# A change to a kernel

A Trainium2 kernel in raw Bass. Each change is traced through the code before it is run; then its result is given, and at the end why.

## The inputs

From the reference program:

~~~python
kernel_name = 'mk_decoder_preln_d1_seqx_r4_b2ba00'
~~~

The reference program's inputs, by name, type and shape:

~~~text
x: float32 [8, 256, 512]
ctx_2048: float32 [8, 256, 512]
mask_Bx1x2048_fk1: float32 [8, 1, 512]
L0_attn_Wq: float32 [2048, 512]
L0_attn_Wk: float32 [2048, 512]
L0_attn_Wv: float32 [2048, 512]
L0_attn_Wg: float32 [2048, 512]
L0_attn_Wo: float32 [512, 2048]
L0_attn_Ws1: float32 [16, 512]
L0_attn_Ws2: float32 [1024, 16]
L0_attn_bs2: float32 [1024]
L0_attn_g_norm_weight: float32 [128]
L0_xattn_Wq: float32 [256, 256]
L0_xattn_bq: float32 [256]
L0_xattn_Wk: float32 [256, 256]
L0_xattn_bk: float32 [256]
L0_xattn_Wv: float32 [256, 256]
L0_xattn_bv: float32 [256]
L0_ffn_weight1: bfloat16 [1408, 512]
L0_ffn_weight2: bfloat16 [1408, 512]
L0_ffn_weight3: bfloat16 [512, 1408]
~~~

## The kernel

This version passes the check below. Parts that the changes do not touch are left out, as marked.

~~~python
from contextlib import ExitStack
import numpy as np
import concourse.bass as bass
from concourse import mybir
F32 = mybir.dt.float32
F32R = mybir.dt.float32r
BF16 = mybir.dt.bfloat16
ALU = mybir.AluOpType
ACT = mybir.ActivationFunctionType
AX_X = mybir.AxisListType.X
B, T, D = 8, 256, 512
N_TOK = B * T
H, DK, M = 16, 128, 64
RANK = 16
P = 128
C = D // P
# ... lines 17 to 21 left out
HTILES = HT // P
# ... lines 23 to 27 left out
NFLAT = FF * D // P
BLK = 64
SBLK = 64
NBLK = FF * D // BLK
# ... lines 32 to 34 left out
XH, XD = 16, 16
# ... lines 36 to 52 left out
def after(eng, sem, value):
    if not (isinstance(value, int) and value <= 0):
        eng.wait_ge(sem, value)
class Scope(ExitStack):
# ... lines 57 to 60 left out
    def sb(self, name, shape, dt=F32):
        return self.enter_context(self.nc.sbuf_tensor(f"{self.tag}_{name}", shape, dt))
    def banks(self, name, n=1):
        return self.enter_context(self.nc.psum_tensor(f"{self.tag}_{name}", [P, n, 512], F32))
    def sems(self, names):
        self.used = [self.enter_context(self.nc.semaphore(f"{self.tag}_{n}")) for n in names.split()]
        return self.used
# ... lines 68 to 73 left out
def self_attention(nc, half, x_in, wqk, wvg, wo, gnorm, ws1, ws2, bs2, tables, masks, ident_in, x1_out):
    with Scope(nc, f"a{half}") as s:
        sb, banks = s.sb, s.banks
        acc = sb("acc", [P, HTILES, D])
        xh = sb("xh", [P, C, HT], F32R)
        xl = sb("xl", [P, C, HT], F32R)
        xn = sb("xn", [P, 2, D])
        stats = sb("stats", [P, 2, 6])
        mv = sb("mv", [P, HTILES, 2])
# ... lines 83 to 89 stand in the diff
        wvg_h, wvg_l = sb("wvg_h", [P, C, 512], F32R), sb("wvg_l", [P, C, 512], F32R)
        wo_h, wo_l = sb("wo_h", [P, 2, D], F32R), sb("wo_l", [P, 2, D], F32R)
        gn = sb("gn", [P, 1])
        ws1r = sb("ws1r", [P, C, RANK])
        ws1_h, ws1_l = sb("ws1_h", [P, C, RANK], F32R), sb("ws1_l", [P, C, RANK], F32R)
        ws2x = sb("ws2x", [32 + RANK + 1, 2 * M])
        s1x = sb("s1x", [32 + RANK + 1, UT])
        rope = sb("rope", [P, 2, 256])
        mask = sb("mask", [P, 2, 384])
        tri = sb("tri", [P, 2, P])
        ident = sb("ident", [P, P])
# ... lines 101 to 116 left out
        ps = banks("ps")
        paw = banks("paw", 2)
        pok = banks("pok")
        po = banks("po", 2)
        (const_in, x_loaded, ws2_in, qk_in, vg_in, wo_in, qk_split, vg_split, wo_split, w_hi, wo_scaled,
         stats_done, var_eps, rstd_done, xn_done, xn_trans, xh_done, xl_done,
         ws1_hi, ws1_done, s1_ready, s1_copied, filled,
         s_ready, clipped, es_done, cum_ready, ln_done, enz_done,
         qk_ready, roped_m, q_read, roped, vg_ready, v_done, g_exp, g_copied, g_one, g_ln, gs_sig, gs_done,
# ... lines 126 to 132 stand in the diff
            "s_ready clipped es_done cum_ready ln_done enz_done "
            "qk_ready roped_m q_read roped vg_ready v_done g_exp g_copied g_one g_ln gs_sig gs_done "
# ... lines 135 to 141 stand in the diff
            unit(0, 0, 0)
            with fori(0, GROUPS - 1) as g:
                unit(UNITS * g + 1, g, 1)
                unit(UNITS * g + 2, g + 1, 0)
            unit(LAST, GROUPS - 1, 1)
            core(LAST, 1)
        block = s.enter_context(nc.Block())
        @block.sync
        def _(sp):
            sp.dma_start(acc[:, 0:4, :], x_in[half, :, 0:4, :]).then_inc(x_loaded, 16)
            sp.dma_start(acc[:, 4:8, :], x_in[half, :, 4:8, :]).then_inc(x_loaded, 16)
            sp.dma_start(ident[:], ident_in).then_inc(const_in, 16)
# ... lines 154 to 157 left out
            sp.dma_start(gn[:], gnorm).then_inc(const_in, 16)
            def load_weights(g):
# ... lines 160 to 166 left out
                sp.dma_start(vg_raw[:], wvg[bass.ds(g, 1)].rearrange("g p c n -> p (g c) n")).then_inc(vg_in, 16)
                after(sp, wo_split, g)
                sp.dma_start(wo_raw[:], wo[bass.ds(g, 1)].rearrange("g p c n -> p (g c) n")).then_inc(wo_in, 16)
            load_weights(0)
            with sp.Fori(1, GROUPS) as g:
                load_weights(g)
            for tt in range(HTILES):
                sp.wait_ge(added, 4 * (UNITS * (GROUPS - 1) + tt // 4) + tt % 4 + 1)
                sp.dma_start(x1_out[half, :, tt, :], acc[:, tt, :]).then_inc(out_done, 16)
# ... lines 176 to 182 stand in the diff
            for i in range(HTILES):
                act.wait_ge(xn_trans, i + 1)
                nc.scalar.activation(xh[:, :, i * P:(i + 1) * P],
                                     pj[:, i % 2, :].rearrange("p (c t) -> p c t", c=C), ACT.Copy).then_inc(xh_done, 1)
            def high_qk(g):
                act.wait_ge(qk_in, 16 * (g + 1))
                after(act, qk_ready, 4 * UNITS * g)
                nc.scalar.activation(wqk_h[:], qk_raw[:], ACT.Copy).then_inc(w_hi, 1)
            def high_vg(g):
# ... lines 192 to 194 left out
            def high_wo(g):
                act.wait_ge(wo_scaled, g + 1)
                after(act, y_ready, 4 * UNITS * g)
                nc.scalar.activation(wo_h[:], wo_raw[:], ACT.Copy).then_inc(w_hi, 1)
            def gate(n, p, tt):
                u = 4 * n + tt
                act.wait_ge(vg_ready, u + 1)
                if not isinstance(n, int) or n >= 2:
                    act.wait_ge(ogT_ready, 2 * n - 2)
# ... lines 204 to 206 left out
                nc.scalar.activation(sig[:, tt % 2, :], pj[:, tt % 2, 256:512], ACT.Exp, scale=-1.0).then_inc(g_exp, 1)
# ... lines 208 to 227 left out
            def core_4(m, pm):
                for h in range(2):
                    act.wait_ge(ogT_ready, 2 * m + h + 1)
                    after(act, y_ready, 4 * m)
                    nc.scalar.activation(ogh[:, h, :], po[:, h, :], ACT.Copy).then_inc(ogh_done, 1)
# ... lines 233 to 262 left out
                    core_4(n - 1, 1 - p)
            def core(m, pm):
                core_1(m, pm)
                core_2(m, pm)
                core_3(m, pm)
                core_4(m, pm)
            high_qk(0)
            units(act.Fori, unit, core)
        @block.gpsimd
# ... lines 272 to 279 stand in the diff
                pool.wait_ge(var_eps, i + 1)
                nc.gpsimd.tensor_tensor(rstd[:, i:i + 1], vare[:, i:i + 1], half_neg[:, 0:1], ALU.pow).then_inc(rstd_done, 1)
            def rope_add(n, j):
                dst = (qr, kr)[j // 2]
                pool.wait_ge(roped_m, 3 * (4 * n + j) + 3)
                after(pool, a_ready, 4 * n)
                nc.gpsimd.tensor_tensor(dst[:, j % 2, :], rm1[:], rm2[:], ALU.add).then_inc(roped, 1)
            def low_qk(g):
                pool.wait_ge(w_hi, 3 * g + 1)
                nc.gpsimd.tensor_tensor(wqk_l[:], qk_raw[:], wqk_h[:].bitcast(F32), ALU.subtract).then_inc(qk_split, 1)
            def low_vg(g):
# ... lines 291 to 305 stand in the diff
                pool.wait_ge(gs_sig, u + 1)
                pool.wait_ge(g_copied, u + 1)
                nc.gpsimd.tensor_tensor(gs[:, p, tt, :], gs[:, p, tt, :], sig[:, tt % 2, :], ALU.mult).then_inc(gs_done, 1)
            def core_1(m, pm):
                pool.wait_ge(ok_max, m + 1)
                after(pool, qve_done, m)
                after(pool, qvT_ready, m)
                nc.gpsimd.tensor_tensor(prob[:].rearrange("p t h m -> p (t h) m"), okn[:].rearrange("p t h m -> p (t h) m"),
                                        okmax[:].rearrange("p (a o) -> p a o", o=1).to_broadcast([P, 8, M]),
# ... lines 315 to 317 left out
                nc.gpsimd.tensor_tensor(okn[:].rearrange("p t h m -> p t (h m)"), prob[:].rearrange("p t h m -> p t (h m)"),
                                        enz[:, pm], ALU.mult).then_inc(prob_enz, 1)
                pool.wait_ge(prob_enz, m + 1)
                pool.wait_ge(prob_inv, m + 1)
                nc.gpsimd.tensor_tensor(prob[:].rearrange("p t h m -> p (t h) m"), okn[:].rearrange("p t h m -> p (t h) m"),
                                        okinv[:].rearrange("p (a o) -> p a o", o=1).to_broadcast([P, 8, M]),
                                        ALU.mult).then_inc(qve_done, 1)
            def core_3(m, pm):
                for b in range(2):
# ... lines 327 to 333 left out
                    nc.gpsimd.tensor_tensor(view, view,
                                            ors[:, 4 * b:4 * b + 4].rearrange("p (a o) -> p a o", o=1).to_broadcast([P, 4, P]),
                                            ALU.mult).then_inc(og_done, 1)
# ... lines 337 to 371 left out
        def _(dve):
            for i in range(HTILES):
                if i in (0, 4):
                    dve.wait_ge(x_loaded, 32)
                nc.vector.bn_stats(stats[:, i % 2, :], acc[:, i, :]).then_inc(stats_done, 1)
                dve.wait_ge(stats_done, 2 * i + 1)
                nc.vector.bn_aggr(mv[:, i, :], stats[:, i % 2, :]).then_inc(stats_done, 1)
                dve.wait_ge(stats_done, 2 * i + 2)
                nc.vector.tensor_scalar(vare[:, i:i + 1], mv[:, i, 1:2], EPS, None, ALU.add).then_inc(var_eps, 1)
            for i in range(HTILES):
                dve.wait_ge(rstd_done, i + 1)
                after(dve, xn_trans, i - 1)
                nc.vector.tensor_scalar(xn[:, i % 2, :], acc[:, i, :], mv[:, i, 0:1], rstd[:, i:i + 1],
                                        ALU.subtract, ALU.mult).then_inc(xn_done, 1)
                if i >= 1:
                    low_x(dve, i - 1)
# ... lines 388 to 394 stand in the diff
                if not isinstance(n, int) or n >= 2:
                    dve.wait_ge(esT_ready, n - 1)
                nc.vector.tensor_scalar(es[:, p], ps[:, 0, :].rearrange("p (t m) -> p t m", t=4), CLAMP, -CLAMP,
                                        ALU.min, ALU.max).then_inc(clipped, 1)
            def rotate(n, j):
                u = 4 * n + j
                dve.wait_ge(qk_ready, u + 1)
                after(dve, roped, u)
                pb = pj[:, j % 2, :].rearrange("p (b t) -> p b t", b=2)
                def table(i, lo, hi):
                    return rope[lo:hi, i:i + 1, :].to_broadcast([hi - lo, 2, 256])
                nc.vector.tensor_tensor(rm1[:].rearrange("p (b t) -> p b t", b=2), pb, table(0, 0, P),
                                        ALU.mult).then_inc(roped_m, 1)
                m2 = rm2[:].rearrange("p (b t) -> p b t", b=2)
                nc.vector.tensor_tensor(m2[0:64], pb[64:128], table(1, 0, 64), ALU.mult).then_inc(roped_m, 1)
                nc.vector.tensor_tensor(m2[64:128], pb[0:64], table(1, 64, 128), ALU.mult).then_inc(roped_m, 1)
            def a_evac(m, i):
                dve.wait_ge(a_ready, 4 * m + i + 1)
                after(dve, o_ready, 2 * m)
                nc.vector.tensor_tensor(aw[:, i, :], paw[:, i % 2, 0:384], mask[:, 0, :], ALU.mult).then_inc(a_masked, 1)
            def ok_chain(m, pm):
# ... lines 416 to 418 left out
                nc.vector.tensor_tensor(okn[:].rearrange("p t h m -> p t (h m)"),
                                        pok[:, 0, :].rearrange("p (t m) -> p t m", t=4), enz[:, pm],
                                        ALU.mult).then_inc(ok_scaled, 1)
# ... lines 422 to 428 left out
            def w2_evac(m, i):
                dve.wait_ge(w2_ready, 4 * m + i + 1)
                nc.vector.tensor_tensor(aw[:, i, :], paw[:, i % 2, 0:384], mask[:, 1, :], ALU.mult).then_inc(w2_masked, 1)
            def norm(m, pm):
                for b in range(2):
# ... lines 434 to 439 left out
                    nc.vector.tensor_scalar(ms[:, 4 * b:4 * b + 4], ms[:, 4 * b:4 * b + 4], 1.0 / DK, EPS,
                                            ALU.mult, ALU.add).then_inc(ms_eps, 1)
                    dve.wait_ge(gs_done, 4 * m + 2 * b + 2)
                    view = gs[:, pm, 2 * b:2 * b + 2, :]
                    nc.vector.tensor_tensor(view, po[:, b, :].rearrange("p (t n) -> p t n", t=2), view,
                                            ALU.mult).then_inc(og_mul, 1)
            def og_low(m):
                for h in range(2):
                    dve.wait_ge(ogh_done, 2 * m + h + 1)
                    nc.vector.tensor_tensor(ogl[:, h, :], po[:, h, :], ogh[:, h, :].bitcast(F32),
                                            ALU.subtract).then_inc(ogl_done, 1)
            def add_out(m, pm):
                for tt in range(4):
                    dve.wait_ge(y_ready, 4 * m + tt + 1)
                    a = acc[:, 4 * pm + tt, :]
                    nc.vector.tensor_tensor(a, po[:, tt % 2, :], a, ALU.add).then_inc(added, 1)
# ... lines 456 to 488 left out
        def _(pe):
            mm = nc.tensor.matmul
            pe.wait_ge(const_in, N_CONST)
            for i in range(HTILES):
                pe.wait_ge(xn_done, i + 1)
                after(pe, xl_done, i - 1)
                for c in range(C):
                    last = nc.tensor.transpose(pj[:, i % 2, c * P:(c + 1) * P], xn[:, i % 2, c * P:(c + 1) * P], ident[:])
# ... lines 497 to 525 left out
            def project_qk(n, g, p, j):
                if j == 0:
                    pe.wait_ge(qk_split, g + 1)
                if j < 2:
                    after(pe, v_done, 4 * (n - 1) + 3 + j)
                    after(pe, g_copied, 4 * (n - 1) + 3 + j)
                    after(pe, g_exp, 4 * (n - 1) + 3 + j)
# ... lines 533 to 541 left out
            def project_vg(n, g, p, tt):
# ... lines 543 to 546 left out
                else:
                    pe.wait_ge(g_exp, 4 * n + tt - 1)
# ... lines 549 to 581 left out
            def transposes(m, pm):
                pe.wait_ge(ln_done, m + 2) if not (isinstance(m, int) and m == LAST) else pe.wait_ge(ln_done, m + 1)
                for tt in range(4):
                    last = nc.tensor.transpose(ps[:, 0, tt * P:(tt + 1) * P], es[:, pm, tt, :], ident[:])
                last.then_inc(esT_ready, 1)
                pe.wait_ge(qve_done, m + 1)
                for tt in range(4):
                    last = nc.tensor.transpose(pok[:, 0, tt * P:(tt + 1) * P],
                                               prob[:, tt].rearrange("p h m -> p (h m)"), ident[:])
# ... lines 591 to 604 left out
            def outputs(m, pm, b):
                after(pe, added, 4 * m)
# ... lines 607 to 614 left out
            def out_transposes(m, pm):
                pe.wait_ge(og_done, 2 * m + 2)
                for h in range(2):
                    for tt in range(4):
                        last = nc.tensor.transpose(po[:, h, tt * P:(tt + 1) * P], gs[:, pm, tt, h * P:(h + 1) * P], ident[:])
                    last.then_inc(ogT_ready, 1)
            def project_out(m, g):
                pe.wait_ge(wo_split, g + 1)
                for tt in range(4):
                    if tt == 0:
                        pe.wait_ge(ogl_done, 2 * m + 2)
                    if tt >= 2:
                        pe.wait_ge(added, 4 * m + tt - 1)
# ... lines 628 to 632 left out
                    last.then_inc(y_ready, 1)
# ... lines 634 to 676 left out
def cross_schedule(with_prep, with_max):
    steps, n_max = [], 0
    for h in range(XH):
        for q in range(4):
# ... lines 681 to 683 left out
            while with_max and n_max < 4 * XH and n_max < (4 * h + q + 1) * 5 // 4:
# ... lines 685 to 690 left out
        if with_max and n_max == 4 * XH:
            steps.append(("rows", 0, 0))
            n_max += 1
    steps += [("av", XH - 1, q) for q in range(4)] + [("take", 3, 0), ("add", 0, 0)]
    return steps
def cross_attention(nc, x1_in, ctx_in, mask_in, mask_cols, mask_all, wq, wk, wv, bqk, bv, ident_in,
                    split_dram, rows_dram, max_dram, x2_out):
    with Scope(nc, "x") as s:
        sb, banks = s.sb, s.banks
        Q = [sb(f"Q{i}", [P, XH // 2, 512], F32R) for i in range(3)]
        K = [sb(f"K{i}", [P, XH // 2, 512], F32R) for i in range(3)]
        xt = sb("xt", [P, 3, 2, 512])
        cx = sb("cx", [P, 2, 512])
# ... lines 704 to 710 stand in the diff
        ident = sb("ident", [P, P])
        full = sb("full", [P, 4, 512])
        hi, lo = sb("hi", [P, 4, 512], F32R), sb("lo", [P, 4, 512], F32R)
# ... lines 714 to 720 stand in the diff
        m8 = sb("m8", [B, 512])
        ra, rb = sb("ra", [B, 512]), sb("rb", [B, 512])
        mq, mk = Q[1][0:B], K[1][0:B]
        pp, pm, pd, pa = banks("pp", 2), banks("pm", 2), banks("pd", 2), banks("pa", 2)
# ... lines 725 to 735 stand in the diff
            prepare(0, 0)
            prepare(1, 1)
            maxima(0, 0)
            with fori(0, 2) as i:
                for r in range(3):
                    step(3 * i + r, r, i, True, True)
            step(6, 0, 2, False, True)
            step(7, 1, 2, False, False)
        block = s.enter_context(nc.Block())
        @block.sync
        def _(sp):
            sp.dma_start(m8[:], mask_all).then_inc(m_in, 16)
            for dst, src in ((mc, mask_cols), (wq_t, wq), (wk_t, wk), (wv_t, wv), (bqk_t, bqk), (ident, ident_in)):
                sp.dma_start(dst[:], src).then_inc(const_in, 16)
            sp.dma_start(bv_t[:], bv.to_broadcast([P, 256])).then_inc(const_in, 16)
# ... lines 751 to 754 left out
            def load(b, r):
                if not isinstance(b, int):
                    sp.wait_ge(x2_stored, 32 * b - 64)
# ... lines 758 to 761 left out
                sp.dma_start(mb[:], mask_in[bass.ds(b, 1), :].to_broadcast([P, 512])).then_inc(c_in, 16)
            def stack(b, r):
# ... lines 764 to 769 left out
                for e in range(2):
                    sp.dma_start(Q[r][64 * e + 48:64 * e + 53].bitcast(F32), rows_dram[bass.ds(b, 1), 0:5, :].rearrange("b r (o t) -> (b r) o t", o=1)
                                 .to_broadcast([5, XH // 2, 512])).then_inc(stack_in[r], 16)
                    sp.dma_start(K[r][64 * e + 48:64 * e + 54].bitcast(F32), rows_dram[bass.ds(b, 1), 5:11, :].rearrange("b r (o t) -> (b r) o t", o=1)
                                 .to_broadcast([6, XH // 2, 512])).then_inc(stack_in[r], 16)
# ... lines 775 to 794 left out
            def step(b, r, k, with_prep, with_max):
# ... lines 796 to 799 left out
                for ct in range(2):
                    sp.wait_ge(x2_done, 2 * b + ct + 1)
                    sp.dma_start(x2_out[bass.ds(b, 1), ct].rearrange("b p d -> (b p) d"), xt[:, r, ct, :]).then_inc(x2_stored, 16)
            batches(sp.Fori, prepare, step, maxima)
            sp.wait_ge(x2_stored, 32 * B)
        @block.scalar
        def _(act):
# ... lines 807 to 815 left out
            def step(b, r, k, with_prep, with_max):
                for what, h, q in cross_schedule(with_prep, with_max):
                    if what == "dot":
                        n = 16 * b + h
                        act.wait_ge(dot_ready, 4 * n + q + 1)
                        if h >= 2:
                            act.wait_ge(av_ready, n - 1)
                        else:
                            after(act, av_ready, 16 * b)
                        nc.scalar.activation(E[:, h % 2, q, :], pd[:, q % 2, :], ACT.Exp, scale=XD ** -0.5).then_inc(exp_done, 1)
                    if what == "project" and h == 2:
                        high(b + 2, 0)
                    if what == "project" and h == 4:
                        high(b + 2, 1)
            batches(act.Fori, prepare, step, maxima)
        @block.gpsimd
# ... lines 832 to 838 stand in the diff
                                        hi[:, 2 * j:2 * j + 2, :].bitcast(F32), ALU.subtract).then_inc(lo_done, 1)
            def rsqrt(b):
                pool.wait_ge(eps_done, b + 1)
                nc.gpsimd.tensor_tensor(rstd[:], vare[:], half_neg[:], ALU.pow).then_inc(rstd_done, 1)
            def values(b, r, j):
                pool.wait_ge(vb_done, 2 * b + j + 1)
                if not isinstance(b, int):
                    pool.wait_ge(av_ready, 16 * b - 32)
                for k in range(2):
                    col = mc[:, bass.ds(b, 1), 2 * j + k:2 * j + k + 1].to_broadcast([P, XH, XD])
                    last = nc.gpsimd.tensor_tensor(vx[:, r, 2 * j + k, :, 0:XD], vb[:, k, :].rearrange("p (h d) -> p h d", h=XH),
                                                   col, ALU.mult)
# ... lines 851 to 865 left out
        def _(dve):
            dve.wait_ge(m_in, 16)
            nc.vector.tensor_scalar(ra[:], m8[:], -NEG_ROOT, NEG_ROOT, ALU.mult, ALU.add).then_inc(rows_a, 1)
            nc.vector.tensor_scalar(rb[:], m8[:], NEG_ROOT, None, ALU.mult).then_inc(rows_a, 1)
            dve.wait_ge(rows_a, 2)
            nc.vector.tensor_copy(mq[:, 0, :], ra[:]).then_inc(rows_a, 1)
            nc.vector.tensor_copy(mq[:, 2, :], rb[:]).then_inc(rows_a, 1)
            nc.vector.tensor_copy(mq[:, 3, :], rb[:]).then_inc(rows_a, 1)
            dve.wait_ge(rows_a, 5)
            nc.vector.tensor_tensor(mq[:, 1, :], ra[:], mq[:, 0, :].bitcast(F32), ALU.subtract).then_inc(rows_a, 1)
            nc.vector.tensor_tensor(mq[:, 4, :], rb[:], mq[:, 2, :].bitcast(F32), ALU.subtract).then_inc(rows_a, 1)
            dve.wait_ge(rows_a, 7)
            nc.vector.tensor_scalar(mk[:, 0:2, :], mq[:, 0:2, :].bitcast(F32), 0.0, -4.0 * NEG_ROOT, ALU.mult, ALU.add).then_inc(rows_b, 1)
            for row, src in ((2, 0), (3, 1), (4, 0)):
                last = nc.vector.tensor_scalar(mk[:, row, :], mq[:, src, :].bitcast(F32), -4.0, None, ALU.mult)
# ... lines 881 to 893 stand in the diff
                nc.vector.tensor_scalar(vare[:], mv[:, :, 1], EPS, None, ALU.add).then_inc(eps_done, 1)
                dve.wait_ge(rstd_done, b + 1)
                after(dve, qk_ready, 4 * b)
                for ct in range(2):
                    last = nc.vector.tensor_scalar(xn[:, ct, :], xt[:, r, ct, :], mv[:, ct, 0:1], rstd[:, ct:ct + 1],
                                                   ALU.subtract, ALU.mult)
                last.then_inc(xn_done, 1)
            def take_projection(b, j):
                if j < 4:
# ... lines 903 to 906 left out
                    nc.vector.scalar_tensor_tensor(full[:, j, :], pp[:, j % 2, :], bqk_t[:, j:j + 1], mb[:],
                                                   ALU.add, ALU.mult).then_inc(full_done, 1)
                else:
# ... lines 910 to 914 left out
                    nc.vector.tensor_tensor(vb[:], pp[:, j % 2, :].rearrange("p (k n) -> p k n", k=2),
                                            bv_t[:].rearrange("p (o n) -> p o n", o=1).to_broadcast([P, 2, 256]),
                                            ALU.add).then_inc(vb_done, 1)
            def row_max(b, h, q):
                n = 64 * b + 4 * h + q
                dve.wait_ge(max_ready, n + 1)
                if h == 0 and q == 0:
                    after(dve, maxT_ready, b)
                nc.vector.reduce_max(mx[:, h % 2, h // 2, q:q + 1], pm[:, q % 2, :], AX_X).then_inc(max_done, 1)
            def max_rows(b):
                dve.wait_ge(maxT_ready, b + 1)
                after(dve, max_out, 16 * b)
                nc.vector.tensor_scalar(mT[:], pm[0:64, 0, 0:P], -1.0, None, ALU.mult).then_inc(maxT_done, 1)
            def take(b, g):
                n = 4 * b + g
                dve.wait_ge(av_ready, 4 * n + 4)
                after(dve, av_done, n)
                o = pa[:, g % 2, 0:16 * (XD + 1)].rearrange("p (a c) -> p a c", c=XD + 1)
                nc.vector.reciprocal(inv[:].rearrange("p (a o) -> p a o", o=1), o[:, :, XD:XD + 1]).then_inc(inv_a, 1)
                dve.wait_ge(inv_a, n + 1)
                i3 = inv[:].rearrange("p (h q) -> p h q", h=4)
                nc.vector.tensor_tensor(i3, i3, mc[:, bass.ds(b, 1), :].to_broadcast([P, 4, 4]), ALU.mult).then_inc(inv_b, 1)
                dve.wait_ge(inv_b, n + 1)
                after(dve, avT_ready, b)
                nc.vector.tensor_tensor(av[:, :, 64 * g:64 * g + 64].rearrange("p q (h d) -> p h q d", h=4),
                                        o[:, :, 0:XD].rearrange("p (h q) d -> p h q d", h=4),
                                        inv[:].rearrange("p (h q o) -> p h q o", h=4, o=1).to_broadcast([P, 4, 4, XD]),
                                        ALU.mult).then_inc(av_done, 1)
            def add(b, r):
                for ct in range(2):
                    dve.wait_ge(avT_ready, b + 1)
                    nc.vector.tensor_tensor(xt[:, r, ct, :], pp[:, ct, :], xt[:, r, ct, :], ALU.add).then_inc(x2_done, 1)
# ... lines 947 to 950 left out
            def maxima(b, r):
                for h in range(XH):
# ... lines 953 to 963 left out
                    if what == "rows":
                        max_rows(b + 1)
                    if what == "take":
                        take(b, h)
                    if what == "add":
                        add(b, r)
            batches(dve.Fori, prepare, step, maxima)
        @block.tensor
# ... lines 972 to 978 stand in the diff
                    if prologue:
                        after(pe, vb_done, 2 * b)
                    else:
                        pe.wait_ge(vb_done, 2 * b)
                        after(pe, x2_done, 2 * b - 4)
                elif j < 2:
                    pass
                elif j == 2:
# ... lines 987 to 1002 left out
            def row_scores(b, r, k, h, q):
                n = 64 * b + 4 * h + q
                if h == 0 and q == 0:
                    pe.wait_ge(stack_in[r], 16 * 28 * k + 16 * 28)
                if h == 0 and q < 2:
                    after(pe, maxT_done, b)
                else:
                    pe.wait_ge(max_done, n - 1)
                e, hp = h % 2, h // 2
# ... lines 1012 to 1020 stand in the diff
                    pe.wait_ge(max_in, 32 * b + 32)
                if h == 0 and q < 2:
                    after(pe, exp_done, 64 * b)
                else:
                    pe.wait_ge(exp_done, n - 1)
                e, hp = h % 2, h // 2
                z = slice(64 * e, 64 * e + STACK_K)
                mm(pd[:, q % 2, :], K[r][z, hp, q * P:(q + 1) * P], Q[r][z, hp, :], start=True, stop=True).then_inc(dot_ready, 1)
            def weighted(b, r, h, q):
                if q == 0:
# ... lines 1031 to 1033 left out
                    if h % 4 == 0:
                        g = h // 4
                        after(pe, av_done, 4 * b if g < 2 else 4 * b + g - 1)
# ... lines 1037 to 1040 left out
                if q == 3:
                    last.then_inc(av_ready, 1)
            def transpose_out(b, r, with_prep):
                pe.wait_ge(av_done, 4 * b + 4)
                if with_prep:
                    pe.wait_ge(vb_done, 2 * b + 6)
                else:
                    after(pe, x2_done, 2 * b)
                for ct in range(2):
                    for q in range(4):
                        last = nc.tensor.transpose(pp[:, ct, q * P:(q + 1) * P], av[:, q, ct * P:(ct + 1) * P], ident[:])
                last.then_inc(avT_ready, 1)
# ... lines 1053 to 1055 left out
            def maxima(b, r):
                for h in range(XH):
# ... lines 1058 to 1076 left out
def nf4_weights(nc, w_in, ones_in, flat_dram, deq_dram, w_out):
    levels, edges = code_book()
    with Scope(nc, "n") as s:
        sb = s.sb
# ... lines 1081 to 1097 left out
        (w_in_done, ones_done, step, flat_out, flat_in, deq_out, deq_in, summed, out_done) = s.sems(
            "w_in_done ones_done step flat_out flat_in deq_out deq_in summed out_done")
# ... lines 1100 to 1103 left out
        def _(sp):
            sp.dma_start(ones[:], ones_in).then_inc(ones_done, 16)
            for i in range(3):
# ... lines 1107 to 1118 left out
                sp.dma_start(w_out[i], scaled[:]).then_inc(out_done, 16)
            sp.wait_ge(out_done, 48)
# ... lines 1121 to 1127 left out
        def _(dve):
            V = nc.vector
            for i in range(3):
# ... lines 1131 to 1136 left out
                after(dve, out_done, 16 * i)
                blocks = w[:].rearrange("p (b n) -> p b n", n=BLK)
                did(V.tensor_reduce(scaler[:], blocks, AX_X, ALU.max, apply_absolute_value=True))
                did(V.reduce_sum(part[:], scaler[:], AX_X))
                dve.wait_ge(summed, i + 1)
                did(V.tensor_scalar(mean[:], total[:], 1.0 / NBLK, None, ALU.mult))
                did(V.reciprocal(inv[:], scaler[:]))
                did(V.tensor_tensor(scaled[:].rearrange("p (b n) -> p b n", n=BLK), blocks,
                                    inv[:].rearrange("p (b o) -> p b o", o=1).to_broadcast([P, BPP, BLK]), ALU.mult))
                dve.wait_ge(flat_in, 16 * i + 16)
                did(V.tensor_scalar(cen[:], sbl[:], mean[0:SBP, 0:1], None, ALU.subtract))
                did(V.tensor_reduce(smax[:], cen[:], AX_X, ALU.max, apply_absolute_value=True))
                did(V.reciprocal(qi[:], smax[:]))
                did(V.tensor_scalar(qf[:], qi[:], 128.0, None, ALU.mult))
                did(V.tensor_tensor(code[:], cen[:], qf[:].rearrange("p (a o) -> p a o", o=1).to_broadcast([SBP, 2, SBLK]), ALU.mult))
                did(V.tensor_scalar(near[:], code[:], 12582912.0, -12582912.0, ALU.add, ALU.add))
                did(V.tensor_scalar(near[:], near[:], -128.0, 127.0, ALU.max, ALU.min))
                did(V.reciprocal(qi[:], qf[:]))
                did(V.tensor_tensor(quo[:], near[:], qi[:].rearrange("p (a o) -> p a o", o=1).to_broadcast([SBP, 2, SBLK]), ALU.mult))
                did(V.tensor_scalar(deq[:], quo[:], mean[0:SBP, 0:1], None, ALU.add))
                for j in range(7):
                    into = neg if j == 0 else tmp[:, j % 2]
                    did(V.tensor_scalar(into if j else neg[:], scaled[:], edges[6 - j], float(levels[6 - j]), ALU.is_le, ALU.mult))
                    if j:
                        did(V.tensor_tensor(neg[:], neg[:], tmp[:, j % 2], ALU.min))
                for j in range(8):
                    did(V.tensor_scalar(tmp[:, j % 2] if j else pos[:], scaled[:], edges[7 + j], float(levels[8 + j]), ALU.is_gt, ALU.mult))
                    if j:
                        did(V.tensor_tensor(pos[:], pos[:], tmp[:, j % 2], ALU.max))
                did(V.tensor_tensor(neg[:], neg[:], pos[:], ALU.add))
                dve.wait_ge(deq_in, 16 * i + 16)
                did(V.tensor_tensor(scaled[:].rearrange("p (b n) -> p b n", n=BLK), neg[:].rearrange("p (b n) -> p b n", n=BLK),
                                    deqb[:].rearrange("p (b o) -> p b o", o=1).to_broadcast([P, BPP, BLK]), ALU.mult))
                assert count[0] == STEPS * (i + 1), (count, STEPS)
    clear(nc, s.used)
def feed_forward(nc, x2_in, w_flat, ident_in, identb_in, out):
    G = N_TOK // 512
    with Scope(nc, "f") as s:
        sb, banks = s.sb, s.banks
        w1, w2 = sb("w1", [P, C, FF], F32R), sb("w2", [P, C, FF], F32R)
        w3 = sb("w3", [P, FT, D], F32R)
        raw = sb("raw", [P, NFLAT], BF16)
# ... lines 1179 to 1195 stand in the diff
            for r in range(FT):
                TILES.append((i, [(slice(r * D + c * P, r * D + (c + 1) * P)) for c in range(C)],
                              w[:, :, r * P:(r + 1) * P]))
        for r in range(FT):
            TILES.append((2, [slice(q * FF + r, q * FF + r + (P - 1) * FT + 1, FT) for q in range(4)],
                          w3[:, r, :].rearrange("p (d q) -> p q d", q=4)))
        @block.sync
        def _(sp):
            sp.dma_start(identb[:], identb_in).then_inc(const_in, 16)
            sp.dma_start(ident[:], ident_in).then_inc(const_in, 16)
# ... lines 1206 to 1212 left out
            def step(g, more):
                after(sp, stored, 64 * g)
# ... lines 1215 to 1217 left out
                for tt in range(4):
                    sp.wait_ge(y_done, 4 * g + tt + 1)
                    sp.dma_start(out[bass.ds(g, 1), tt].rearrange("g p d -> (g p) d"), xr[:, tt, :]).then_inc(stored, 16)
# ... lines 1221 to 1223 left out
            sp.wait_ge(stored, 64 * G)
        @block.gpsimd
        def _(pool):
            nc.gpsimd.memset(half_neg[:], -0.5).then_inc(filled, 1)
            pool.wait_ge(filled, 1)
# ... lines 1229 to 1231 left out
            def hidden(g, f):
                n = FT * g + f
                pool.wait_ge(hh_done, n + 1)
                after(pool, y_ready, 4 * g)
# ... lines 1236 to 1246 left out
        def _(act):
# ... lines 1248 to 1255 left out
            def step(g, more):
                for f in range(FT + 1):
# ... lines 1258 to 1265 left out
                    if f >= 1:
                        n = FT * g + f - 1
                        act.wait_ge(hf_done, n + 1)
                        after(act, y_ready, 4 * g)
# ... lines 1270 to 1274 left out
                high(0, tt)
            with act.Fori(0, G - 1) as g:
                step(g, True)
            step(G - 1, False)
        @block.vector
        def _(dve):
            V = nc.vector
            def norm_stats(g):
                dve.wait_ge(x_in, 16 * g + 16)
# ... lines 1284 to 1291 stand in the diff
                V.tensor_scalar(vare[:], mv[:, :, 1], EPS, None, ALU.add).then_inc(eps_done, 1)
            def normed(g, tt):
                dve.wait_ge(rstd_done, g + 1)
                if tt >= 2:
                    dve.wait_ge(t_ready, 4 * g + tt - 1)
                else:
                    after(dve, t_ready, 4 * g)
                V.tensor_scalar(xn[:, tt % 2, :], xt[:, tt, :], mv[:, tt, 0:1], rstd[:, tt:tt + 1],
                                ALU.subtract, ALU.mult).then_inc(xn_done, 1)
            def low(g, tt):
                dve.wait_ge(xh_done, 4 * g + tt + 1)
                V.tensor_tensor(xl[:, :, tt * P:(tt + 1) * P], pt[:, tt % 2, :].rearrange("p (c t) -> p c t", c=C),
                                xh[:, :, tt * P:(tt + 1) * P].bitcast(F32), ALU.subtract).then_inc(xl_done, 1)
            def add(g, tt):
                dve.wait_ge(r_in, 16 * g + 16)
                dve.wait_ge(y_ready, 4 * g + tt + 1)
                V.tensor_tensor(xr[:, tt, :], po[:, tt % 2, :], xr[:, tt, :], ALU.add).then_inc(y_done, 1)
            def step(g, more):
                for f in range(FT):
# ... lines 1311 to 1321 left out
                    V.tensor_tensor(hf[:, f % 2, :], pb[:, f % 2, :], sil[:, f % 2, :], ALU.mult).then_inc(hf_done, 1)
# ... lines 1323 to 1343 left out
        def _(pe):
            mm = nc.tensor.matmul
            pe.wait_ge(const_in, 32)
            def transpose_x(g, tt):
# ... lines 1348 to 1352 left out
                for c in range(C):
                    last = nc.tensor.transpose(pt[:, tt % 2, c * P:(c + 1) * P], xn[:, tt % 2, c * P:(c + 1) * P], ident[:])
# ... lines 1355 to 1364 left out
            def step(g, more):
# ... lines 1366 to 1381 left out
                for tt in range(4):
                    pe.wait_ge(hl_done, FT * g + FT)
                    if tt >= 2:
                        pe.wait_ge(y_done, 4 * g + tt - 1)
                    else:
                        after(pe, y_done, 4 * g)
# ... lines 1388 to 1391 left out
                    last.then_inc(y_ready, 1)
# ... lines 1393 to 1399 left out
def decoder(nc, a, out):
    x1 = nc.dram_tensor("x1_scratch", [B, 2, P, D], F32).ap()
    x2 = nc.dram_tensor("x2_scratch", [B, 2, P, D], F32).ap()
# ... lines 1403 to 1408 left out
    for half in range(HALVES):
        self_attention(nc, half, a["x"], a["wqk"], a["wvg"], a["wo"], a["gnorm"], a["ws1"], a["ws2"], a["bs2"],
                       a["tables"], a["masks"], a["ident"],
                       x1.rearrange("(h b) t p d -> h p (b t) d", h=HALVES))
    nf4_weights(nc, a["w"], a["ones"], scalers, rebuilt, weights)
    cross_attention(nc, x1, a["ctx"], a["mask"], a["maskc"], a["mask"], a["wq"], a["wk"], a["wv"], a["bqk"], a["bv"],
                    a["ident"], parts, rows, maxima, x2)
    feed_forward(nc, x2.rearrange("(g b) t p d -> g (b t) p d", b=2), weights, a["ident"], a["identb"],
                 out.rearrange("(g b) (t p) d -> g (b t) p d", b=2, p=P))
def lay_out(i):
# ... lines 1419 to 1428 left out
    return {
        "x": c(i["x"].reshape(HALVES, HTILES, P, D).transpose(0, 2, 1, 3)),
        "wqk": c(np.concatenate([heads(i["L0_attn_Wq"]), heads(i["L0_attn_Wk"])], axis=3).reshape(GROUPS, P, C, 512)),
        "wvg": c(np.concatenate([heads(i["L0_attn_Wv"]), heads(i["L0_attn_Wg"])], axis=3).reshape(GROUPS, P, C, 512)),
        "wo": c(i["L0_attn_Wo"].reshape(D, GROUPS, 2, P).transpose(1, 3, 2, 0)),
# ... lines 1434 to 1442 left out
        "ctx": c(i["ctx_2048"].reshape(B, 2, P, D)),
        "mask": c(i["mask_Bx1x2048_fk1"].reshape(B, D)),
# ... lines 1445 to 1450 left out
        "ident": np.eye(P, dtype=np.float32),
    }
def kernel(**inputs):
# ... lines 1454 to 1459 left out
    out = nc.dram_tensor("out", [B, T, D], F32, kind="ExternalOutput").ap()
# ... lines 1461 to 1463 left out
~~~

## The check

Each version is built for the chip and then run in the instruction-level simulator with its race detector on. The run must end, and the outputs must be finite and agree with the reference within bounds. A version can fail by a data race, a semaphore race, a deadlock, NaN or inf, wrong values, a read of memory that it has not written, or a refusal by the build. The simulator fills memory that was never written with NaN and refuses most reads of bytes that still belong to an earlier tile.

## Change 1, to the kernel above

~~~diff
--- before.py
+++ after.py
@@ -83,7 +83,7 @@
         vare = sb("vare", [P, HTILES])
         rstd = sb("rstd", [P, HTILES])
         half_neg = sb("half_neg", [P, 8])
-        one = sb("one", [P, 2])
+        one, carry = sb("one", [P, 2]), sb("carry", [P, 2])
         qk_raw, vg_raw = sb("qk_raw", [P, C, 512]), sb("vg_raw", [P, C, 512])
         wo_raw = sb("wo_raw", [P, 2, D])
         wqk_h, wqk_l = sb("wqk_h", [P, C, 512], F32R), sb("wqk_l", [P, C, 512], F32R)
@@ -126,7 +126,7 @@
          a_ready, a_masked, ok_ready, ok_scaled, ok_max, ok_sub, prob_exp, prob_sum, prob_inv,
          prob_enz, qve_done, qvT_ready, qvT_done, esT_ready, esT_done,
          w2_ready, w2_masked, o_ready, squared, ms_sum, ms_eps, ors_done, og_mul, og_done,
-         ogT_ready, ogh_done, ogl_done, y_ready, added, out_done) = s.sems(
+         ogT_ready, ogh_done, ogl_done, y_ready, added, out_done, carried) = s.sems(
             "const_in x_loaded ws2_in qk_in vg_in wo_in qk_split vg_split wo_split w_hi wo_scaled "
             "stats_done var_eps rstd_done xn_done xn_trans xh_done xl_done "
             "ws1_hi ws1_done s1_ready s1_copied filled "
@@ -135,7 +135,7 @@
             "a_ready a_masked ok_ready ok_scaled ok_max ok_sub prob_exp prob_sum prob_inv "
             "prob_enz qve_done qvT_ready qvT_done esT_ready esT_done "
             "w2_ready w2_masked o_ready squared ms_sum ms_eps ors_done og_mul og_done "
-            "ogT_ready ogh_done ogl_done y_ready added out_done")
+            "ogT_ready ogh_done ogl_done y_ready added out_done carried")
         N_CONST = 16 * 6
         LAST = UNITS * GROUPS - 1
         def units(fori, unit, core):
@@ -176,7 +176,7 @@
             sp.wait_ge(out_done, 16 * HTILES)
         @block.scalar
         def _(act):
-            act.wait_ge(filled, 2)
+            act.wait_ge(filled, 3)
             nc.scalar.activation(one[:, 1:2], one[:, 0:1], ACT.Ln)
             act.wait_ge(const_in, N_CONST)
             nc.scalar.activation(ws1_h[:], ws1r[:], ACT.Copy).then_inc(ws1_hi, 1)
@@ -272,8 +272,9 @@
         def _(pool):
             nc.gpsimd.memset(half_neg[:], -0.5).then_inc(filled, 1)
             nc.gpsimd.memset(one[:], 1.0).then_inc(filled, 1)
+            nc.gpsimd.memset(carry[:], 0.0).then_inc(filled, 1)
             nc.gpsimd.memset(s1x[:], 1.0).then_inc(filled, 1)
-            pool.wait_ge(filled, 3)
+            pool.wait_ge(filled, 4)
             pool.wait_ge(ws1_hi, 1)
             nc.gpsimd.tensor_tensor(ws1_l[:], ws1r[:], ws1_h[:].bitcast(F32), ALU.subtract).then_inc(ws1_done, 1)
             for i in range(HTILES):
@@ -291,15 +292,15 @@
                 pool.wait_ge(w_hi, 3 * g + 2)
                 nc.gpsimd.tensor_tensor(wvg_l[:], vg_raw[:], wvg_h[:].bitcast(F32), ALU.subtract).then_inc(vg_split, 1)
             def low_wo(g):
-                pool.wait_ge(wo_in, 16)
                 pool.wait_ge(wo_in, 16 * (g + 1))
-                nc.gpsimd.tensor_scalar(wo_raw[:], wo_raw[:], gn[:, 0:1], None, ALU.mult).then_inc(wo_scaled, 1)
+                nc.gpsimd.tensor_tensor(wo_raw[:], wo_raw[:], gn[:].rearrange("p (a o) -> p a o", o=1).to_broadcast([P, 2, D]), ALU.mult).then_inc(wo_scaled, 1)
                 pool.wait_ge(w_hi, 3 * g + 3)
                 nc.gpsimd.tensor_tensor(wo_l[:], wo_raw[:], wo_h[:].bitcast(F32), ALU.subtract).then_inc(wo_split, 1)
             def gate_one(n, tt):
                 u = 4 * n + tt
-                pool.wait_ge(g_exp, 1)
                 pool.wait_ge(g_exp, u + 1)
+                after(pool, carried, u)
+                nc.gpsimd.tensor_tensor(carry[:, 1:2], carry[:, 0:1], carry[:, 0:1], ALU.mult).then_inc(carried, 1)
                 nc.gpsimd.tensor_scalar(sig[:, tt % 2, :], sig[:, tt % 2, :], 1e18, 1.0, ALU.min, ALU.add).then_inc(g_one, 1)
             def gate_mul(n, p, tt):
                 u = 4 * n + tt
@@ -388,7 +389,7 @@
             low_x(dve, HTILES - 1)
             for p in range(UNITS):
                 dve.wait_ge(s1_ready, p + 1)
-                dve.wait_ge(filled, 3)
+                dve.wait_ge(filled, 4)
                 nc.vector.tensor_copy(s1x[32 * p:32 * p + RANK, :], pj[0:RANK, p, :]).then_inc(s1_copied, 1)
             def clip(n, p):
                 dve.wait_ge(s_ready, n + 1)
@@ -704,7 +705,7 @@
         mb = sb("mb", [P, 512])
         mc = sb("mc", [P, B, 4])
         xn = sb("xn", [P, 2, 512])
-        stats, mv = sb("stats", [P, 2, 6]), sb("mv", [P, 2, 2])
+        stats, mv, carry = sb("stats", [P, 2, 6]), sb("mv", [P, 2, 2]), sb("carry", [P, 1])
         vare, rstd, half_neg = sb("vare", [P, 2]), sb("rstd", [P, 2]), sb("half_neg", [P, 2])
         wq_t, wk_t, wv_t = sb("wq", [P, 2, 256]), sb("wk", [P, 2, 256]), sb("wv", [P, 2, 256])
         bqk_t, bv_t = sb("bqk", [P, 4]), sb("bv", [P, 256])
@@ -714,7 +715,7 @@
         vb = sb("vb", [P, 2, 256])
         vx = sb("vx", [P, 3, 4, XH, XD + 1])
         E = sb("E", [P, 2, 4, 512])
-        mx = sb("mx", [P, 2, XH // 2, 4])
+        mx = sb("mx", [P, 4, XH // 2, 4])
         mT = sb("mT", [64, P], F32R)
         inv = sb("inv", [P, 16])
         av = sb("av", [P, 4, 256])
@@ -725,11 +726,11 @@
         (const_in, rows_a, rows_b, rows_out, filled, x_in, c_in, m_in, stat, aggr, eps_done, rstd_done, xn_done,
          qk_ready, full_done, hi_done, lo_done, split_out, stack_0, stack_1, stack_2, pv_ready, vb_done, vx_done,
          max_ready, max_done, maxT_ready, maxT_done, max_out, max_in, dot_ready, exp_done,
-         av_ready, inv_a, inv_b, av_done, avT_ready, x2_done, x2_stored) = s.sems(
+         av_ready, inv_a, inv_b, av_done, avT_ready, x2_done, x2_stored, carried) = s.sems(
             "const_in rows_a rows_b rows_out filled x_in c_in m_in stat aggr eps_done rstd_done xn_done "
             "qk_ready full_done hi_done lo_done split_out stack_0 stack_1 stack_2 pv_ready vb_done vx_done "
             "max_ready max_done maxT_ready maxT_done max_out max_in dot_ready exp_done "
-            "av_ready inv_a inv_b av_done avT_ready x2_done x2_stored")
+            "av_ready inv_a inv_b av_done avT_ready x2_done x2_stored carried")
         N_CONST = 16 * 7
         stack_in = (stack_0, stack_1, stack_2)
         def batches(fori, prepare, step, maxima):
@@ -832,7 +833,8 @@
         def _(pool):
             nc.gpsimd.memset(half_neg[:], -0.5).then_inc(filled, 1)
             nc.gpsimd.memset(vx[:], 1.0).then_inc(filled, 1)
-            pool.wait_ge(filled, 2)
+            nc.gpsimd.memset(mx[:], 0.0).then_inc(filled, 1)
+            pool.wait_ge(filled, 3)
             def low(b, j):
                 pool.wait_ge(hi_done, 2 * b + j + 1)
                 nc.gpsimd.tensor_tensor(lo[:, 2 * j:2 * j + 2, :], full[:, 2 * j:2 * j + 2, :],
@@ -881,13 +883,15 @@
             last.then_inc(rows_b, 1)
             nc.vector.tensor_scalar(mk[:, 5, :], ra[:], 0.0, 1.0, ALU.mult, ALU.add).then_inc(rows_b, 1)
             dve.wait_ge(const_in, N_CONST)
+            dve.wait_ge(filled, 3)
             def norm(b, r):
                 dve.wait_ge(x_in, 16 * b + 16)
                 after(dve, rstd_done, b)
                 for ct in range(2):
                     nc.vector.bn_stats(stats[:, ct, :], xt[:, r, ct, :]).then_inc(stat, 1)
-                dve.wait_ge(stat, 2)
                 dve.wait_ge(stat, 2 * b + 2)
+                after(dve, carried, b)
+                nc.vector.tensor_copy(carry[:, 0:1], stats[:, 0, 0:1]).then_inc(carried, 1)
                 for ct in range(2):
                     nc.vector.bn_aggr(mv[:, ct, :], stats[:, ct, :]).then_inc(aggr, 1)
                 dve.wait_ge(aggr, 2 * b + 2)
@@ -972,7 +976,7 @@
         def _(pe):
             mm = nc.tensor.matmul
             pe.wait_ge(const_in, N_CONST)
-            pe.wait_ge(filled, 2)
+            pe.wait_ge(filled, 3)
             def project(b, j, prologue=False):
                 if j == 0:
                     pe.wait_ge(xn_done, b + 1)
@@ -1012,9 +1016,8 @@
                 z = slice(64 * e, 64 * e + STACK_K - 1)
                 mm(pm[:, q % 2, :], Q[r][z, hp, q * P:(q + 1) * P], K[r][z, hp, :], start=True, stop=True).then_inc(max_ready, 1)
             def transpose_max(b):
-                pe.wait_ge(max_done, 64)
                 pe.wait_ge(max_done, 64 * b + 64)
-                nc.tensor.transpose(pm[0:64, 0, 0:P], mx[:].rearrange("p e h q -> p (e h q)"), ident[:]).then_inc(maxT_ready, 1)
+                nc.tensor.transpose(pm[:, 0, 0:P], mx[:].rearrange("p e h q -> p (e h q)"), ident[:]).then_inc(maxT_ready, 1)
             def dot(b, r, h, q):
                 n = 64 * b + 4 * h + q
                 if h == 0 and q == 0:
@@ -1179,17 +1182,17 @@
         identb, ident = sb("identb", [P, P], BF16), sb("ident", [P, P])
         xt, xr, xn = sb("xt", [P, 4, D]), sb("xr", [P, 4, D]), sb("xn", [P, 2, D])
         xh, xl = sb("xh", [P, C, 512], F32R), sb("xl", [P, C, 512], F32R)
-        stats, mv = sb("stats", [P, 4, 6]), sb("mv", [P, 4, 2])
+        stats, mv, carry = sb("stats", [P, 4, 6]), sb("mv", [P, 4, 2]), sb("carry", [P, 1])
         vare, rstd, half_neg = sb("vare", [P, 4]), sb("rstd", [P, 4]), sb("half_neg", [P, 4])
         sil, hf = sb("sil", [P, 2, 512]), sb("hf", [P, 2, 512])
         hh, hl = sb("hh", [P, FT, 512], F32R), sb("hl", [P, FT, 512], F32R)
         pa, pb, po, pt = banks("pa", 2), banks("pb", 2), banks("po", 2), banks("pt", 2)
         (const_in, raw_in, w_ready, w_taken, filled, x_in, r_in, stat, aggr, eps_done, rstd_done, xn_done,
          t_ready, xh_done, xl_done, a_ready, b_ready, sil_done, hf_done, hh_done, hl_done,
-         y_ready, y_done, stored) = s.sems(
+         y_ready, y_done, stored, carried) = s.sems(
             "const_in raw_in w_ready w_taken filled x_in r_in stat aggr eps_done rstd_done xn_done "
             "t_ready xh_done xl_done a_ready b_ready sil_done hf_done hh_done hl_done "
-            "y_ready y_done stored")
+            "y_ready y_done stored carried")
         block = s.enter_context(nc.Block())
         TILES = []
         for i, w in enumerate((w1, w2)):
@@ -1284,8 +1287,9 @@
                 after(dve, rstd_done, g)
                 for tt in range(4):
                     V.bn_stats(stats[:, tt, :], xt[:, tt, :]).then_inc(stat, 1)
-                dve.wait_ge(stat, 4)
                 dve.wait_ge(stat, 4 * g + 4)
+                after(dve, carried, g)
+                V.tensor_copy(carry[:, 0:1], stats[:, 0, 0:1]).then_inc(carried, 1)
                 for tt in range(4):
                     V.bn_aggr(mv[:, tt, :], stats[:, tt, :]).then_inc(aggr, 1)
                 dve.wait_ge(aggr, 4 * g + 4)
~~~

### Trace

1. Hunks in order.
 - Attention buffers: `carry` [P, 2], 8 bytes a partition.
 - Attention semaphores: `carried` added to both the tuple and the string.
 - ScalarE: `filled` wait 2 becomes 3.
 - GpSimd: memset of `carry`, third of four; its wait becomes 4.
 - `low_wo`: the `wo_in` 16 wait goes; `tensor_scalar` by `gn` becomes `tensor_tensor` by a broadcast `gn`.
 - `gate_one`: the `g_exp` 1 wait goes; a multiply into `carry[:, 1:2]` with `carried` is added.
 - VectorE: the `filled` wait before the `s1x` copy becomes 4.
 - Cross attention: `carry` [P, 1]; `mx` grows from 64 to 128 elements a partition; `carried` added; memset of `mx`; GpSimd and PE `filled` waits 2 to 3, VectorE gains one of 3.
 - `norm`: `stat` 2 wait goes; a copy of `stats[:, 0, 0:1]` to `carry` is added.
 - `transpose_max`: `max_done` 64 wait goes; output becomes `pm[:, 0, 0:P]`.
 - Feed forward: `carry`, `carried`; `stat` 4 wait goes; a copy is added.

2. Attention `filled`. Increments are half_neg 1, one 2, carry 3, s1x 4, all from GpSimd. ScalarE needs `one`, the second memset; 3 is stricter and is reached by memsets that wait on nothing. VectorE needs the `s1x` memset before `nc.vector.tensor_copy(s1x[...])`: that is now the fourth, and the wait reads 4. Had it stayed 3, that wait alone would not have covered the `s1x` memset. GpSimd waits for 4 before anything reads `half_neg` or `carry`. Each Q7 core takes its instructions in FIFO order, so a later memset's completion on all cores covers the earlier ones. The counts agree.

3. `low_wo`. Does dropping `wo_in` 16 free a read? The kept wait is `pool.wait_ge(wo_in, 16 * (g + 1))`: g = 0 gives 16, a middle g = 3 gives 64, always at least 16. One DMA of 16 per g feeds it, so the dropped wait was implied.
 Operand: `gn` is [P, 1]; `p (a o) -> p a o` with o = 1 gives [P, 1, 1], broadcast to [P, 2, D]. The same kind of shape is already broadcast in `values`, where `mc[:, bass.ds(b, 1), 2*j+k:...]` is [P, 1, 1] sent to [P, XH, XD] on the same engine. Both inputs are SBUF F32 and the output sits exactly on in0. The product is the same value per partition. `gn` is loaded under `const_in`; GpSimd passed `ws1_hi`, which ScalarE raises after `act.wait_ge(const_in, N_CONST)`. Ordered and legal.

4. `gate_one`. u = 4n + tt. The kept `pool.wait_ge(g_exp, u + 1)` is at least 1, so the dropped wait adds nothing.
 For u = 0, `after` skips, and the multiply reads column 0 (memset, covered by `filled` 4), writes column 1, and raises `carried` to 1. u = 1 waits for 1, which only the u = 0 multiply supplies. A middle u = 30 waits for 30, the last u waits for u. Could the wait be unreachable? It waits on increments earlier in its own queue, provided calls come in u order; the call sites are left out, but `g_exp` and `g_one` are counted by the same u. Write after write on column 1 is ordered by that wait, and the input column is never rewritten. 0 × 0 is finite, and nothing printed consumes it. The `sig` instruction beneath keeps its own waits.

5. Cross attention space. `mx` adds 256 bytes and `carry` 4. Q and K take 98304; xt 12288; cx 4096; mb 2048; mc 128; xn 4096; wq, wk, wv 6144; bv 1024; ident 512; full 8192; hi and lo 16384; vb 2048; vx 13056; E 16384; mx 512; mT 512; av 4096; m8, ra, rb 6144: 195968, plus under 1 KiB of small ones. The Trainium skill's SBUF page gives about 208 KiB usable, 212992 bytes, so there is ample room.

6. Cross `filled`. half_neg 1, vx 2, mx 3. PE waits 3 before it can read `mx`; the earlier meaning (vx filled) is included. Could the zeroing of `mx` fall on top of a `reduce_max` result? VectorE now has `dve.wait_ge(filled, 3)` before `norm` and all `row_max` calls, so the memset precedes every VectorE write. GpSimd does these memsets before any wait, so no cycle arises.

7. `transpose_max`. The view `p e h q -> p (e h q)` is now [P, 128] with index 32e + 4h + q. `row_max` writes `mx[:, h % 2, h // 2, q:q+1]`, e in {0, 1}, so columns 0 to 63, the same positions as before; columns 64 to 127 are the memset zeros. A NaN there would have been a worry; the memset removes it.
 The output of [128, 128] goes to `pm[:, 0, 0:P]`, 512 bytes of bank 0, all four quadrants instead of two. Does anyone touch the added quadrants at the time? `pm` bank 0 was written by `row_scores` on PE itself, in issue order, and read by `row_max`. `pe.wait_ge(max_done, 64 * b + 64)` demands all 64 reads of batch b: b = 0 gives 64, b = 3 gives 256, b = 7 gives 512. The dropped 64 is implied. Afterwards `max_rows` reads `pm[0:64, 0, 0:P]` behind `maxT_ready`, rows 0 to 63 unchanged, and the next batch's first scores wait for `maxT_done` b. Those scores use `start=True`, so leftover bits do not matter. `ident` is [P, P], matching the 128 input partitions.
 Rewriting `mx` for the next batch is held by `after(dve, maxT_ready, b)`.

8. `norm`. `stat` 2b + 2 is at least 2, so the removed wait is implied. The copy reads `stats[:, 0, 0:1]`, complete by that wait. b = 0 skips `carried`; b = 1 waits 1; b = 7 waits 7, each supplied by the preceding call.
 New question: the next batch's `bn_stats` overwrites `stats` before any wait on `carried`. Is the old copy finished? In batch b the copy precedes `bn_aggr` on VectorE; `dve.wait_ge(aggr, 2 * b + 2)` then gates the `vare` instruction. ScalarE and VectorE queues are strict FIFO by the Trainium skill's PSUM page, so the aggregate's completion stands behind the copy. Next, `after(dve, rstd_done, b)` holds the following `bn_stats` on a chain from those aggregates. The read is closed off, and `carry` itself has no other user.

9. Feed forward repeats step 8 with 4 tiles: `stat` 4g + 4, `carried` g, then `aggr` 4g + 4 and `rstd_done` g. g = 0 skips, g = 1 waits 1, g = 3 waits 3. The copied element is written by the tt = 0 `bn_stats`, inside the counted four. Each scope's `carried` is in its own `s.sems`, hence in `s.used`; the `clear` line after the attention scope is left out, while the printed `clear(nc, s.used)` shows the form used.

10. Weighing. Every removed wait is implied by the one under it; every added instruction writes scratch that nothing printed uses, or zeros that land in unread rows. The riskiest new access is PE's read of the enlarged `mx` with its wider write of `pm` bank 0; `pe.wait_ge(filled, 3)` and `pe.wait_ge(max_done, 64 * b + 64)` close it. What remains is the unseen call sites. The forecast is a pass.

Verdict before the run: it passes the check (chance of passing: 93 in 100).

### Result

The version passed the check.

## Why change 1 passed

A near version failed with a data race:

~~~text
RaceCondition: Single-core race (core 0)
READ(a0_carry) without proper synchronization with prior op WRITE(a0_carry) which is Pool instruction #25, but this READ is only synchronized with Pool instructions through #23.
Prior Instruction I-968 :  PL TensorTensor wait:S[a0_g_exp]>=1 out=[dt.float32@a0_carry_set:[[1, 128], [1, 1]]] in=[dt.float32@a0_carry_set:[[1, 128], [1, 1]], dt.float32@a0_carry_set:[[1, 128], [1, 1]]] op=AluOpType.mult 
Current Instruction I-971 :  PL TensorTensor wait:S[a0_g_exp]>=2 out=[dt.float32@a0_carry_set:[[1, 128], [1, 1]]] in=[dt.float32@a0_carry_set:[[1, 128], [1, 1]], dt.float32@a0_carry_set:[[1, 128], [1, 1]]] op=AluOpType.mult 
~~~

From that version to this one (the hunks that bear on the fault; 4 others are left out):

~~~diff
--- before.py
+++ after.py
@@ -84,5 +84,5 @@
         rstd = sb("rstd", [P, HTILES])
         half_neg = sb("half_neg", [P, 8])
-        one, carry = sb("one", [P, 2]), sb("carry", [P, 1])
+        one, carry = sb("one", [P, 2]), sb("carry", [P, 2])
         qk_raw, vg_raw = sb("qk_raw", [P, C, 512]), sb("vg_raw", [P, C, 512])
         wo_raw = sb("wo_raw", [P, 2, D])
@@ -127,5 +127,5 @@
          prob_enz, qve_done, qvT_ready, qvT_done, esT_ready, esT_done,
          w2_ready, w2_masked, o_ready, squared, ms_sum, ms_eps, ors_done, og_mul, og_done,
-         ogT_ready, ogh_done, ogl_done, y_ready, added, out_done) = s.sems(
+         ogT_ready, ogh_done, ogl_done, y_ready, added, out_done, carried) = s.sems(
             "const_in x_loaded ws2_in qk_in vg_in wo_in qk_split vg_split wo_split w_hi wo_scaled "
             "stats_done var_eps rstd_done xn_done xn_trans xh_done xl_done "
@@ -136,5 +136,5 @@
             "prob_enz qve_done qvT_ready qvT_done esT_ready esT_done "
             "w2_ready w2_masked o_ready squared ms_sum ms_eps ors_done og_mul og_done "
-            "ogT_ready ogh_done ogl_done y_ready added out_done")
+            "ogT_ready ogh_done ogl_done y_ready added out_done carried")
         N_CONST = 16 * 6
         LAST = UNITS * GROUPS - 1
@@ -300,5 +300,6 @@
                 u = 4 * n + tt
                 pool.wait_ge(g_exp, u + 1)
-                nc.gpsimd.tensor_tensor(carry[:], carry[:], carry[:], ALU.mult)
+                after(pool, carried, u)
+                nc.gpsimd.tensor_tensor(carry[:, 1:2], carry[:, 0:1], carry[:, 0:1], ALU.mult).then_inc(carried, 1)
                 nc.gpsimd.tensor_scalar(sig[:, tt % 2, :], sig[:, tt % 2, :], 1e18, 1.0, ALU.min, ALU.add).then_inc(g_one, 1)
             def gate_mul(n, p, tt):
~~~

The place most easily broken is the multiply added to `gate_one`, which runs once per u on one small buffer. The near version read and wrote the same bytes: `nc.gpsimd.tensor_tensor(carry[:], carry[:], carry[:], ALU.mult)`, with no increment. Its message names the pair: I-968, waiting only on `g_exp` >= 1, wrote `a0_carry`. I-971, waiting only on `g_exp` >= 2, read it, synchronized with Pool through #23 while the write was #25. `g_exp` comes from ScalarE and says nothing about the earlier Pool write.

Two edits mend this. Reading `carry[:, 0:1]` and writing `carry[:, 1:2]` leaves the input untouched after the memset, which `pool.wait_ge(filled, 4)` orders; that alone removes the reported read after write. The write after write left on column 1 is ordered by `.then_inc(carried, 1)` and `after(pool, carried, u)`: u = 0 skips, u = 1 needs the one increment of u = 0.

The deciding rule comes from the message: for two Pool compute instructions on the same bytes, the detector does not accept Pool program order alone as synchronization. The GPSIMD page likewise wants a semaphore wait where another core wrote. Here both operands start at partition 0, so each core meets its own bytes; harm on a chip was not run.

The copies in the two norm routines also wait for and raise `carried`, but no message names them.

The trace in hindsight. The forecast was right. Step 4 decided it: the input column is never rewritten, and the writes to column 1 are chained by `carried`. Recounted: the named buffers in step 5 total 195968 bytes, `max_done` reaches 64, 256 and 512 for b = 0, 3 and 7, and G is 4, so the last g is 3. Step 4 rested on left-out call sites for the order of u; the run's end without deadlock settles that, and the near message shows `g_exp` >= 1 followed by >= 2. Step 5 estimated its small buffers, and step 9 leaned on a left-out `clear` line. The pass settles these for this build and this simulator run.

To carry over. When an instruction added to a repeated GpSimd routine reads or rewrites its own scratch, check that the previous trip's write, or a later GpSimd compute instruction, raises a semaphore which the next trip waits for, or that an explicit drain stands between; a wait on another engine's count orders it only if that count was raised behind a wait that covers the write.
